# A change to a kernel

A Trainium2 kernel in raw Bass. Each change is traced through the code before it is run; then its result is given, and at the end why.

## The inputs

From the reference program:

~~~python
kernel_name = 'mk_adj_preln_d4_adj_r2_8ca995'
~~~

The reference program's inputs, by name, type and shape:

~~~text
x: float32 [3327, 256]
adj: int32 [3327, 3327]
L0_gnn_W_lin: float32 [256, 256]
L0_gnn_attn_w: float32 [64]
L1_gnn_W: float32 [256, 256]
L2_gnn_WQ: float32 [256, 256]
L2_gnn_WK: float32 [256, 256]
L2_gnn_WV: float32 [256, 256]
L2_gnn_we: float32 [1, 32]
L2_gnn_be: float32 [1]
L3_gnn_W_self: float32 [256, 256]
L3_gnn_b_self: float32 [256]
L3_gnn_W_nb: float32 [256, 256]
L3_gnn_b_nb: float32 [256]
L3_gnn_W_comb: float32 [512, 256]
L3_gnn_b_comb: float32 [256]
~~~

## The kernel

This version passes the check below. Parts that the changes do not touch are left out, as marked.

~~~python
from contextlib import ExitStack
import concourse.bass as bass
from concourse import mybir
F32 = mybir.dt.float32
F16 = mybir.dt.float16
BF16 = mybir.dt.bfloat16
FP8 = mybir.dt.float8e4
I32 = mybir.dt.int32
U16 = mybir.dt.uint16
U8 = mybir.dt.uint8
ALU = mybir.AluOpType
ACT = mybir.ActivationFunctionType
AX = mybir.AxisListType
N = 3327
P = 128
NT = -(-N // P)
NP = NT * P
LAST = N - (NT - 1) * P
D = 256
KC = D // P
HEADS = 8
HD = D // HEADS
# ... lines 23 to 26 left out
WSC = 1024.0
PSC = HSC * WSC
FP8_ONE = 0x38
CH = 512
# ... lines 31 to 33 left out
class Kernel:
# ... lines 35 to 38 left out
    def sem(self, name):
        self.layer_sems.append(self.nc.alloc_semaphore(name=name))
        return self.layer_sems[-1]
# ... lines 42 to 46 left out
    def settle(self, eng):
        eng.sem_inc(self.s_settled, 1)
    def sb(self, ctx, name, shape, dt):
        return ctx.enter_context(self.nc.sbuf_tensor(name, shape, dt))
    def ps(self, ctx, name, shape, dt=F32):
        return ctx.enter_context(self.nc.psum_tensor(name, shape, dt))
    def dram(self, name, shape, dt):
        return self.nc.dram_tensor(name, shape, dt, kind="Internal").ap()
def setup_constants(k, x_dram, attn_w):
    nc = k.nc
    s_x, s_zero, s_ones, s_id, s_cols = (k.sem(n) for n in ("s_x", "s_x_zero", "s_const_ones", "s_identity", "s_attn_cols"))
# ... lines 58 to 88 left out
def transpose_adjacency(k, adj_dram):
    nc = k.nc
    s_rows = [[k.sem(f"s_adj_rows{s}{f}") for f in range(2)] for s in range(2)]
    HALF = NP // 2
    cut = lambda f: slice(f * HALF, (f + 1) * HALF)
    s_used, s_corner, s_tr, s_evac, s_pad = (
        k.sem(n) for n in ("s_adj_used", "s_corner", "s_adj_tr", "s_adj_evac", "s_adj_pad"))
    STEPS = NT // 2 - 1
    with ExitStack() as c:
        rows = k.sb(c, "adj_rows", [P, 2, NP], I32)
# ... lines 99 to 102 left out
        def _(sp):
            sp.wait_ge(s_pad, 1)
            for s in range(2):
                for f in range(2):
                    c1 = N if f else HALF
                    sp.dma_start(rows[:, s, f * HALF:c1], adj_dram[s * P:(s + 1) * P, f * HALF:c1]).then_inc(s_rows[s][f], 16)
            with sp.Fori(0, STEPS - 1) as i:
                for s in range(2):
                    for f in range(2):
                        c1 = N if f else HALF
# ... lines 113 to 115 left out
            for f in range(2):
                c1 = N if f else HALF
# ... lines 118 to 120 left out
            for f in range(2):
                c1 = N if f else HALF
# ... lines 123 to 129 left out
        def _(act):
            def convert(t, s, step):
                act.wait_ge(s_tr, t + 1)
                for f in range(2):
                    act.wait_ge(s_rows[s][f], 16 * (step + 1))
                    nc.scalar.activation(a16[:, s, cut(f)], rows[:, s, cut(f)], ACT.Copy,
                                         accum_out=k.deg[:, f, bass.ds(t, 1)]).then_inc(s_used, 1)
# ... lines 137 to 146 left out
            def transpose(t, s, final=False):
                pe.wait_ge(s_evac, t + 1)
                for f in range(2):
                    if final and f == 1:
                        pe.wait_ge(s_corner, 1)
                    else:
                        pe.wait_ge(s_used, 2 * t + f + 1)
                    for jt in range(f * NT // 2, (f + 1) * NT // 2):
                        last = nc.tensor.transpose(tr[:, s, jt * P:(jt + 1) * P], a16[:, s, jt * P:(jt + 1) * P], k.ident16[:])
                last.then_inc(s_tr, 1)
# ... lines 157 to 162 left out
        def _(dve):
            dve.sem_inc(s_evac, 2)
            def evacuate(t, s):
                dve.wait_ge(s_tr, t + 3)
                nc.vector.tensor_scalar(k.adjT[:, bass.ds(t, 1), :, :].rearrange("p t j i -> p (t j i)").bitcast(U8),
                                        tr[:, s, 0:NP], float(FP8_ONE), None, ALU.mult).then_inc(s_evac, 1)
# ... lines 169 to 175 left out
def normalise(k, tag, hT, weights, h_nat=None, adjT_dram=None, also=None):
# ... lines 177 to 184 left out
    with ExitStack() as c:
        H = k.sb(c, f"{tag}_h", [P, NT, D], F32)
# ... lines 187 to 189 left out
        rt, nb = sm[:, 1, :], sm[:, 5, :]
# ... lines 191 to 206 left out
        def _(dve):
            more("vector_first", dve)
            def factors(half, n):
                t0, t1 = halves[half]
                ve, rt, rs, a, b, nb = (sm[:, i, t0:t1] for i in range(6))
# ... lines 212 to 238 left out
            for i in range(nw):
                dve.wait_ge(s_hi, i + 1)
                wt = weights[i][1]
# ... lines 242 to 257 left out
        def _(act):
# ... lines 259 to 265 left out
            for i in range(nw):
                act.wait_ge(s_tr, i + 1)
                nc.scalar.activation(weights[i][1](0), pt[:, i % NB, :].rearrange("p (k n) -> p k n", k=KC), ACT.Copy,
                                     scale=WSC).then_inc(s_hi, 1)
# ... lines 270 to 317 left out
STEP = 2.0 ** 60
def gat_project(k, hT, w, el_dram, GE):
# ... lines 320 to 326 left out
    with ExitStack() as c:
# ... lines 328 to 369 left out
        def _(act):
            act.wait_ge(s_wa, 1)
            nc.scalar.activation(w[:, 0, :, D:D + 16], pg[:, 0, 0:32].rearrange("p (k n) -> p k n", k=KC), ACT.Copy,
                                 scale=WSC).then_inc(s_wahi, 1)
# ... lines 374 to 381 left out
def gat_factors(k, xv_dram, HC, GE, spare):
# ... lines 383 to 390 left out
    steps = [(f, h) for f in (1, 0) for h in range(HEADS)]
# ... lines 392 to 488 left out
def gat_sums(k, el_dram, xv_dram, HC):
    nc = k.nc
    tag = "b0"
    GN = max(gn for _, gn in GROUPS)
# ... lines 493 to 500 left out
    with ExitStack() as c:
# ... lines 502 to 508 left out
        S = k.sb(c, f"{tag}_S", [P, GN, 2, G1], F32)
# ... lines 510 to 520 left out
        def _(sp):
            sp.wait_ge(k.s_adjT_out, 16)
            for group, (g0, gn) in enumerate(GROUPS):
                with sp.Fori(0, HEADS // 2) as i:
                    for p in range(2):
                        h = 2 * i + p
                        sp.wait_ge(s_y, count(group, h) + 1)
                        for f in range(2):
                            sp.dma_start(xb[:, p, f].rearrange("p t n -> p (t n)"),
                                         xv_dram[f, bass.ds(h, 1)].rearrange("h p n -> p (h n)")).then_inc(s_in[p], 16)
                        sp.dma_start(elr[:, p, 0:gn * P],
                                     el_dram[bass.ds(h, 1), g0 * P:(g0 + gn) * P].to_broadcast([P, gn * P])).then_inc(s_in[p], 16)
                        sp.dma_start(hc[:, p].rearrange("p f t -> p (f t)"),
                                     HC[:, bass.ds(h, 1), 0:2].rearrange("p h f t -> p (h f t)")).then_inc(s_in[p], 16)
        @block.scalar
        def _(act):
# ... lines 537 to 546 left out
            def head(group, h, p, previous):
                n, cols = count(group, h), GROUPS[group][1] * P
                arrived(act, n, p)
                for jt in range(NT):
                    if COPY_AT <= jt < COPY_AT + BANKS and previous:
                        copy_sums(*previous, 1 - p, jt - COPY_AT)
                    if jt in STEP_ACT:
                        step_free(act, n, jt)
                        k.settle(act)
                        nc.scalar.activation(C[:, step_slot(jt)[0], 0:cols], elr[:, p, 0:cols], ACT.Sigmoid,
                                             bias=hc[:, p, 1, jt:jt + 1], scale=STEP, saturate=False).then_inc(s_ca, 1)
            act.sem_inc(s_y, 2)
# ... lines 559 to 572 left out
        def _(dve):
            def combine(group, h, p, stage):
# ... lines 575 to 590 left out
                elif stage == 2:
                    nc.vector.tensor_tensor(Sg[:, :, 0, :], Tg, Sg[:, :, 1, :], ALU.add).then_inc(s_t, 1)
                elif stage == 3:
                    nc.vector.reciprocal(rg, Sg[:, :, 0, HD]).then_inc(s_t, 1)
# ... lines 595 to 597 left out
                else:
                    xs = k.X[:, g0:g0 + gn, bass.ds(h * HD, HD)]
                    nc.vector.tensor_tensor(xs, xs, Tg[:, :, 0:HD], ALU.add).then_inc(s_use, 1)
            def head(group, h, p, previous):
# ... lines 602 to 604 left out
                for jt in range(NT):
# ... lines 606 to 612 left out
                    for tiles, done in ((STEP_ACT, s_ca), (STEP_DVE, s_cd)):
                        if jt in tiles:
                            dve.wait_ge(done, n * len(tiles) + tiles.index(jt) + 1)
                    dve.wait_ge(s_mm, n * NT + jt + 1)
                    nc.vector.tensor_tensor(words(B[:, slot(p, jt)], gn), words(C[:, step_slot(jt)[0]], gn),
                                            k.adjT[:, g0:g0 + gn, jt, :].bitcast(I32), ALU.bitwise_and).then_inc(s_sel, 1)
            dve.sem_inc(s_use, 2)
            dve.sem_inc(s_t, 2 * TS)
            dve.sem_inc(s_sel, NT)
# ... lines 622 to 625 left out
        def _(pe):
            pe.sem_inc(s_mm, RING)
# ... lines 628 to 669 left out
CT = 2
# ... lines 671 to 675 left out
    same = [j for j in range(NC) if in_ring(j, ring) == in_ring(jp, ring)]
# ... lines 677 to 687 left out
def cosine_project(k, hT, w, WnT, WHhi, WHlo, rcol, r_dram):
    nc = k.nc
    s_w, s_hi, s_lo, s_sm, s_sq, s_rt, s_rT, s_out, s_row, s_T, s_tp, s_th, s_tl = (
        k.sem(f"s_p1_{n}") for n in ("w", "hi", "lo", "sm", "sq", "rt", "rT", "out", "row", "T", "tp", "th", "tl"))
# ... lines 692 to 694 left out
    with ExitStack() as c:
# ... lines 696 to 705 left out
        s_rr = [k.sem(f"s_p1_rr{i}") for i in range(2)]
        @block.sync
        def _(sp):
# ... lines 709 to 711 left out
            for m, (c0, cn) in enumerate(CHUNKS):
                if m >= 2:
                    sp.wait_ge(s_T, 2 * (m - 1))
                sp.dma_start(rrow[:, m % 2, 0:cn], r_dram[c0:c0 + cn].unsqueeze(0).to_broadcast([P, cn])).then_inc(s_rr[m % 2], 16)
# ... lines 716 to 736 left out
        def _(act):
            for t in range(NT):
                act.wait_ge(s_w, t + 1)
                nc.scalar.activation(WHhi[:, t, 0:D], pw[:, t % NB, 0:D], ACT.Copy, scale=WHSC / PSC).then_inc(s_hi, 1)
                if t >= 2:
                    act.wait_ge(s_sq, t - 1)
                nc.scalar.activation(junk[:, t % 2, :], pw[:, t % NB, 0:D], ACT.Square, scale=1.0 / PSC,
                                     accum_out=n2[:, t:t + 1]).then_inc(s_sq, 1)
# ... lines 745 to 747 left out
            nc.scalar.activation(rT[:], pr[0:NT, 0:P], ACT.Copy).then_inc(s_rT, 1)
            for j, (m, c0, cn) in enumerate(slots):
                act.wait_ge(s_T, j + 1)
                nc.scalar.activation(WnT[:, 0, m, c0:c0 + cn], T[:, j % 3, 0:cn], ACT.Copy).then_inc(s_th, 1)
        @block.vector
        def _(dve):
# ... lines 754 to 767 left out
            nc.vector.tensor_scalar(sm[:, 3, :], sm[:, 3, :], -0.5, 1.5, ALU.mult, ALU.add).then_inc(s_sm, 1)
# ... lines 769 to 773 left out
            def low(j):
                m, c0, cn = slots[j]
# ... lines 776 to 788 left out
def cosine_attend(k, WnT, WHhi, WHlo, rcol, r_dram, adjT_dram, spare):
    nc = k.nc
    s_q, s_ln, s_cf, s_dot, s_t, s_e, s_em, s_hi, s_lo, s_mm, s_rd, s_x, s_own = (
        k.sem(f"s_c1_{n}") for n in ("q", "ln", "cf", "dot", "t", "e", "em", "hi", "lo", "mm", "rd", "x", "own"))
    s_in = [k.sem(f"s_c1_in{i}") for i in range(2)]
# ... lines 794 to 799 left out
    with ExitStack() as c:
# ... lines 801 to 815 left out
        s_c = k.sem("s_c1_shift")
        block = c.enter_context(nc.Block())
        @block.sync
        def _(sp):
            def chunk(c, q, last):
                sp.wait_ge(s_em, (c + 1) * NC)
                sp.dma_start(mv[:, q].rearrange("p a k n -> p (a k) n"),
                             WnT[:, :, :, bass.ds(c * CW, CW)].rearrange("p a k n -> p (a k) n")).then_inc(s_in[q], 16)
                sp.dma_start(rr[:, q, :], r_dram[bass.ds(c * CW, CW)].unsqueeze(0).to_broadcast([P, CW])).then_inc(s_in[q], 16)
                sp.dma_start(ad[:, q].rearrange("p t j i -> p t (j i)").bitcast(U8),
                             adjT_dram[bass.ds(c * CT, CT)].rearrange("t p n -> p t n").bitcast(U8)).then_inc(s_in[q], 16)
            over_chunks(sp, chunk)
        def arrived(eng, c, q):
            eng.wait_ge(s_in[q], 24 * (c - q) + 48)
        @block.gpsimd
        def _(pool):
            nc.gpsimd.memset(shift[:], ESHIFT).then_inc(s_c, 1)
            def chunk(c, q, last):
# ... lines 834 to 836 left out
                for jp in range(NC):
                    for j in range(2):
                        ins = nc.gpsimd.tensor_scalar(Q[q][:, jp, j * CW:(j + 1) * CW], rr[:, q, :],
                                                      rcol[:, 1, 2 * jp + j:2 * jp + j + 1], 1.0, ALU.mult, ALU.add)
                    ins.then_inc(s_q, 1)
            over_chunks(pool, chunk)
        @block.scalar
        def _(act):
            act.sem_inc(s_cf, 2 * NC)
            act.wait_ge(s_c, 1)
            def factor(c, q, jp):
                first = isinstance(c, int) and c == 0
                if jp == 0 or first and jp == EARLY:
                    j0, j1 = (jp, NC if jp else EARLY) if first else (0, NC)
                    act.wait_ge(s_q, c * NC + j1)
                    nc.scalar.activation(Q[q][:, j0:j1], Q[q][:, j0:j1], ACT.Ln).then_inc(s_ln, 1)
                    act.wait_ge(s_ln, 1 if first and jp == 0 else c + 2)
                act.wait_ge(s_t, c * NC + prior_use(jp, RC))
                nc.scalar.activation(CF[:, in_ring(jp, RC), :], Q[q][:, jp, :], ACT.Exp, scale=-1.0).then_inc(s_cf, 1)
            def weight(c, q, jp):
                act.wait_ge(s_t, c * NC + jp + 1 + NC)
                act.wait_ge(s_em, (c + 1) * NC + prior_use(jp, RE))
                nc.scalar.activation(E[:, in_ring(jp, RE), :], T[:, in_ring(jp, RT), :], ACT.Exp, scale=1.0 / (NSC * NSC),
                                     bias=shift[:, 0:1]).then_inc(s_e, 1)
# ... lines 861 to 870 left out
            with act.Fori(0, NC // 2 - 1) as i:
# ... lines 872 to 876 left out
        def _(dve):
            dve.sem_inc(s_t, NC)
            dve.sem_inc(s_em, 2 * NC)
            dve.sem_inc(s_x, 2)
# ... lines 881 to 885 left out
            def select(c, q, jp):
                dve.wait_ge(s_e, c * NC + jp + 1 + NC)
                dve.wait_ge(s_lo, c * NC + prior_use(jp, RM))
                k.settle(dve)
# ... lines 890 to 900 left out
            def finish(c, q):
# ... lines 902 to 904 left out
                for t in range(CT):
                    xs = k.X[:, bass.ds(c * CT + t, 1), :].rearrange("p t d -> p (t d)")
                    ins = nc.vector.scalar_tensor_tensor(xs, pa[:, q, t, 0:D], rden[:, q, t:t + 1], xs, ALU.mult, ALU.add)
                ins.then_inc(s_x, 1)
            def chunk(c, q, last, first=False):
                arrived(dve, c, q)
                for t in range(CT):
                    own = ad[:, q, t, bass.ds(c * CT + t, 1), :].rearrange("p t i -> p (t i)").bitcast(I32)
                    ins = nc.vector.tensor_tensor(own, own, k.ident8[:].bitcast(I32), ALU.bitwise_or)
                ins.then_inc(s_own, 1)
                dve.wait_ge(s_own, c + 1)
                for jp in range(NC):
                    if jp == FINISH_AT and not first:
# ... lines 918 to 924 left out
                    elif not first:
                        low(c - 1, 1 - q, NC - 1)
                    high(c, q, jp)
            dve.sem_inc(s_lo, NC)
            sim(0, 0, 0)
            chunk(0, 0, False, True)
            with dve.Fori(0, NC // 2 - 1) as i:
# ... lines 932 to 938 left out
        def _(pe):
            pe.sem_inc(s_mm, NC)
            pe.sem_inc(s_e, NC)
# ... lines 942 to 951 left out
            def sums(c, q, jp):
                if jp == 0:
                    pe.wait_ge(s_x, c + 1)
                pe.wait_ge(s_lo, c * NC + jp + 1 + NC)
                for j in range(2):
                    jt = 2 * jp + j
                    for t in range(CT):
                        col = j * CW + t * P
                        first, final = jt == 0, jt == NT - 1
                        hi, lo = EH[:, in_ring(jp, RS), col:col + P], EL[:, in_ring(jp, RS), col:col + P]
                        nc.tensor.matmul(pa[:, q, t, 0:D + 1], hi, WHhi[:, jt, :], start=first, stop=False, skip_group_check=True)
                        nc.tensor.matmul(pa[:, q, t, 0:D], hi, WHlo[:, jt, :], start=False, stop=False, skip_group_check=True)
                        last = nc.tensor.matmul(pa[:, q, t, 0:D + 1], lo, WHhi[:, jt, :], start=False, stop=final, skip_group_check=True)
                last.then_inc(s_mm, 1)
            def chunk(c, q, last):
                for jp in range(NC):
                    ahead = step_ahead(c, q, jp, DOTS_AHEAD, last)
                    if ahead:
                        dots(*ahead)
                    sums(c, q, jp)
            for jp in range(DOTS_AHEAD):
                dots(0, 0, jp)
            over_chunks(pe, chunk)
def layer1(k, ap, adjT_dram):
    with ExitStack() as c:
        r_dram = k.dram("r_dram", (NP,), F32)
        w = k.sb(c, "w_cos", [P, 2, KC, D], F16)
        rcol = k.sb(c, "rcol", [P, 2, NT], F32)
        k.ident8 = k.sb(c, "ident8", [P, P], FP8)
        hT = k.sb(c, "hT1", [P, 2 * KC * NP], F16)
        hTv = hT[:].rearrange("p (a k n) -> p a k n", a=2, k=KC)
        normalise(k, "n1", hTv, [(ap["L1_gnn_W"], lambda part: w[:, part, :, :])])
        WnT = k.sb(c, "WnT", [P, 2, KC, NP], F16)
        WHhi = k.sb(c, "WHhi", [P, NT, D + 1], F16)
        WHlo = k.sb(c, "WHlo", [P, NT, D], F16)
        cosine_project(k, hTv, w, WnT, WHhi, WHlo, rcol, r_dram)
        cosine_attend(k, WnT, WHhi, WHlo, rcol, r_dram, adjT_dram, hT[:])
KROWS = 3 * HD + 2
QKSC = 1024.0
SHARP = 2.0 ** 20
MASK = 2.0 ** 60
SCH = 4
SW = NP // SCH
# ... lines 995 to 1001 stand in the diff
        k.sem(f"s_p2_{n}") for n in ("in", "v", "vh", "vl", "p", "T", "hi", "lo", "we", "be", "st"))
    prods = hi_lo_products(KC)
    NB = 3
    slots = [(s, m, c0, cn) for s in range(2) for m in range(KC) for c0, cn in CHUNKS]
    with ExitStack() as c:
        T = k.sb(c, "p2_T", [P, 3, CH], F32)
        we = k.sb(c, "p2_we", [P, 2], F32)
        beh = k.sb(c, "p2_beh", [KROWS, 1], F16)
        pv = k.ps(c, "p2_pv", [P, NB, CH])
        pt = k.ps(c, "p2_pt", [P, NB, CH])
        block = c.enter_context(nc.Block())
        B0 = 3 * HD
        @block.gpsimd
        def _(pool):
            nc.gpsimd.memset(KS[B0:KROWS], QKSC)
        @block.sync
        def _(sp):
            for q in range(P // HD):
                sp.dma_start(we[q * HD:(q + 1) * HD, 0:1], ap["L2_gnn_we"].rearrange("o d -> d o")).then_inc(s_in, 16)
            sp.dma_start(be[B0:KROWS, 0:1], ap["L2_gnn_be"].unsqueeze(0).to_broadcast([2, 1])).then_inc(s_in, 16)
            for s, src in ((0, KT), (1, QT)):
                for m in range(KC):
                    sp.wait_ge(s_lo, len(CHUNKS) * (s * KC + m + 1))
                    for q in range(4):
                        for r in range(3):
                            part = (0, 0, 1)[r] if s == 0 else (0, 1, 0)[r]
                            rows = slice(r * HD, (r + 1) * HD)
                            dst = KS[rows, 4 * m + q, :] if s == 0 else q_dram[rows, 4 * m + q, :]
                            sp.dma_start(dst, src[q * HD:(q + 1) * HD, part, m, :]).then_inc(s_st, 16)
            sp.wait_ge(s_st, 16 * 2 * HEADS * 3)
        @block.vector
        def _(dve):
            dve.wait_ge(s_in, 16 * (P // HD + 1))
            nc.vector.tensor_scalar(we[:, 1:2], we[:, 0:1], QKSC, None, ALU.mult).then_inc(s_we, 1)
            nc.vector.tensor_scalar(be[B0:KROWS, 1:2], be[B0:KROWS, 0:1], QKSC, None, ALU.mult).then_inc(s_be, 1)
            dve.wait_ge(s_be, 1)
            nc.vector.tensor_copy(beh[B0:KROWS], be[B0:KROWS, 1:2]).then_inc(s_be, 1)
            dve.wait_ge(s_be, 2)
            nc.vector.tensor_tensor(be[B0:KROWS, 2:3], beh[B0:KROWS], k.ident[B0:KROWS, B0 + 1:B0 + 2], ALU.mult).then_inc(s_be, 1)
            dve.wait_ge(s_be, 3)
            nc.vector.tensor_tensor(be[B0:KROWS, 3:4], be[B0:KROWS, 1:2], be[B0:KROWS, 2:3], ALU.subtract).then_inc(s_be, 1)
            dve.wait_ge(s_we, 1)
            def low(j):
                s, m, c0, cn = slots[j]
                dst = (KT, QT)[s]
                dve.wait_ge(s_hi, j + 1)
                nc.vector.tensor_tensor(dst[:, 1, m, c0:c0 + cn], T[:, j % 3, 0:cn], dst[:, 0, m, c0:c0 + cn],
                                        ALU.subtract).then_inc(s_lo, 1)
            for j, (s, m, c0, cn) in enumerate(slots):
# ... lines 1051 to 1053 left out
                if s == 0:
                    nc.vector.tensor_scalar(T[:, j % 3, 0:cn], pt[:, j % NB, 0:cn], HD ** -0.5 * QKSC / PSC, we[:, 1:2],
                                            ALU.mult, ALU.add).then_inc(s_T, 1)
                else:
                    nc.vector.tensor_scalar(T[:, j % 3, 0:cn], pt[:, j % NB, 0:cn], QKSC / PSC, None, ALU.mult).then_inc(s_T, 1)
                if j >= 1:
                    low(j - 1)
            low(len(slots) - 1)
            for t in range(NT):
                b, e = t // 2, t % 2
                dve.wait_ge(s_vh, t + 1)
                nc.vector.scalar_tensor_tensor(Vhl[:, b, e, :, HD:2 * HD], pv[:, t % NB, 0:D].rearrange("p (h d) -> p h d", d=HD),
                                               QKSC / HEADS / PSC, Vhl[:, b, e, :, 0:HD], ALU.mult, ALU.subtract).then_inc(s_vl, 1)
        @block.scalar
        def _(act):
            for j, (s, m, c0, cn) in enumerate(slots):
                act.wait_ge(s_T, j + 1)
                nc.scalar.activation((KT, QT)[s][:, 0, m, c0:c0 + cn], T[:, j % 3, 0:cn], ACT.Copy).then_inc(s_hi, 1)
            for t in range(NT):
                act.wait_ge(s_v, t + 1)
                nc.scalar.activation(Vhl[:, t // 2, t % 2, :, 0:HD], pv[:, t % NB, 0:D].rearrange("p (h d) -> p h d", d=HD),
                                     ACT.Copy, scale=QKSC / HEADS / PSC).then_inc(s_vh, 1)
        @block.tensor
        def _(pe):
            for j, (s, m, c0, cn) in enumerate(slots):
                if j >= NB:
                    pe.wait_ge(s_T, j - NB + 1)
                for n, (kc, a, b) in enumerate(prods):
                    last = nc.tensor.matmul(pt[:, j % NB, 0:cn], w[:, 1 - s, a, kc, m * P:(m + 1) * P], hT[:, b, kc, c0:c0 + cn],
                                            start=(n == 0), stop=(n == len(prods) - 1))
                last.then_inc(s_p, 1)
            for t in range(NT):
                blk, e = t // 2, t % 2
                if t >= NB:
                    pe.wait_ge(s_vl, t - NB + 1)
                for n, (kc, a, b) in enumerate(prods):
# ... lines 1090 to 1117 stand in the diff
        ps = k.ps(c, "h2_ps", [P, 2, 2, CH])
# ... lines 1119 to 1301 stand in the diff
        KS = k.sb(c, "KS", [KROWS, HEADS, NP], F16)
        be = k.sb(c, "be", [KROWS, 4], F32)
        Vhl = k.sb(c, "Vhl", [P, NB2, 2, HEADS, 2 * HD], F16)
        with ExitStack() as c1:
            w = k.sb(c1, "w_hard", [P, 3, 2, KC, D], F16)
            hT = k.sb(c1, "hT2", [P, 2, KC, NP], F16)
            part_of = lambda i: lambda part: w[:, i, part, :, :]
            normalise(k, "n2", hT, [(ap[f"L2_gnn_W{n}"], part_of(i)) for i, n in enumerate("QKV")])
            QT = k.sb(c1, "QT", [P, 2, KC, NP], F16)
            KT = k.sb(c1, "KT", [P, 2, KC, NP], F16)
            hard_project(k, ap, hT, w, QT, KT, KS, Vhl, be, q_dram)
        hard_attend(k, ap["adj"], KS, Vhl, be, q_dram)
def mean_weights(k, c, ap, m, bias, ideg_dram):
    nc = k.nc
    s_in, s_tr, s_cp, s_bb, s_mm, s_hi, s_deg, s_rT, s_out, s_b = (
        k.sem(f"s_w3_{n}") for n in ("in", "tr", "cp", "bb", "mm", "hi", "deg", "rT", "out", "b"))
    raw = k.sb(c, "w3_raw", [P, 2, KC, D], F32)
    wt = k.sb(c, "w3_t", [P, 2, KC, D], F32)
    comb = k.sb(c, "w3_comb", [P, 2, KC, D], F32)
    bcol = k.sb(c, "w3_bcol", [P, 2, KC], F32)
    bb = k.sb(c, "w3_bb", [P, 2, KC, P], F32)
    bc = k.sb(c, "w3_bc", [P, D], F32)
    dg = k.sb(c, "w3_deg", [P, 2, NT], F32)
    dT = k.sb(c, "w3_degT", [NT, P], F32)
    pt = k.ps(c, "w3_pt", [P, 2, CH])
    pm = k.ps(c, "w3_pm", [P, 2, CH])
    pd, pb = pm[:, 1, :], pt[:, 0, :]
    srcs = [(ap["L3_gnn_W_self"], ap["L3_gnn_b_self"]), (ap["L3_gnn_W_nb"], ap["L3_gnn_b_nb"])]
    LOADS = 2 * (1 + KC) + 2
    def on_sync(sp):
        for s, (w, b) in enumerate(srcs):
# ... lines 1333 to 1341 left out
    def vector_first(dve):
        nc.vector.tensor_tensor(dg[:, 1, :], k.deg[:, 0, :], k.deg[:, 1, :], ALU.add).then_inc(s_deg, 1)
# ... lines 1344 to 1350 left out
    def vector_last(dve):
# ... lines 1352 to 1356 left out
        nc.vector.tensor_tensor(bias[:], pb[:, 0:D], bc[:], ALU.add)
    def tensor_first(pe):
# ... lines 1359 to 1367 left out
        for s in range(2):
# ... lines 1369 to 1371 left out
            for kn in range(KC):
                for kc in range(KC):
                    last = nc.tensor.matmul(pm[:, s, kn * D:(kn + 1) * D], wt[:, s, kc, kn * P:(kn + 1) * P], comb[:, s, kc, :],
# ... lines 1375 to 1382 left out
    def scalar_first(act):
        act.wait_ge(s_tr, 1)
        nc.scalar.activation(dT[:], pd[0:NT, 0:P], ACT.Copy).then_inc(s_rT, 1)
    def scalar_mid(act):
        for s in range(2):
            act.wait_ge(s_tr, s + 2)
            nc.scalar.activation(wt[:, s].rearrange("p k n -> p (k n)"), pt[:, s, :], ACT.Copy).then_inc(s_cp, 1)
    def scalar_last(act):
        for s in range(2):
            act.wait_ge(s_mm, s + 1)
            nc.scalar.activation(m[:, 0, s], pm[:, s, :].rearrange("p (k n) -> p k n", k=KC), ACT.Copy, scale=WSC).then_inc(s_hi, 1)
# ... lines 1394 to 1396 left out
def mean_aggregate(k, hT, Hn, m, bias, ideg_dram, adjT_dram, out_dram):
    nc = k.nc
    s_agg, s_T, s_hi, s_lo, s_mm, s_t, s_x, s_ideg, s_st = (
        k.sem(f"s_m3_{n}") for n in ("agg", "T", "hi", "lo", "mm", "t", "x", "ideg", "st"))
    s_in = [k.sem(f"s_m3_in{i}") for i in range(2)]
    prods = hi_lo_products(KC)
    with ExitStack() as c:
        ad = k.sb(c, "m3_ad", [P, 2, CT, NT, P], FP8)
        idr = k.sb(c, "m3_ideg", [P, NP], F32)
# ... lines 1406 to 1408 left out
        pa = k.ps(c, "m3_pa", [P, 2, KC, CH])
        po = k.ps(c, "m3_po", [P, 2, CT, D])
        block = c.enter_context(nc.Block())
        @block.sync
        def _(sp):
            def load(c, q):
                sp.wait_ge(s_agg, c + 1)
                sp.dma_start(ad[:, q].rearrange("p t j i -> p t (j i)").bitcast(U8),
                             adjT_dram[bass.ds(c * CT, CT)].rearrange("t p n -> p t n").bitcast(U8)).then_inc(s_in[q], 16)
            def store(c):
                sp.wait_ge(s_x, c + 1)
                sp.dma_start(out_dram[bass.ds(c * CW, CW), :].rearrange("(t p) d -> p t d", p=P),
                             k.X[:, bass.ds(c * CT, CT), :]).then_inc(s_st, 16)
            load(0, 0)
            sp.dma_start(idr[:], ideg_dram.unsqueeze(0).to_broadcast([P, NP])).then_inc(s_ideg, 16)
            load(1, 1)
            with sp.Fori(0, NC // 2 - 1) as i:
                for q in range(2):
                    load(2 * i + 2 + q, q)
                    store(2 * i + q)
            load(NC - 1, 0)
            store(NC - 3)
            store(NC - 2)
            sp.wait_ge(s_x, NC)
            sp.dma_start(out_dram[(NT - 2) * P:(NT - 1) * P, :], k.X[:, NT - 2, :]).then_inc(s_st, 16)
            sp.dma_start(out_dram[(NT - 1) * P:N, :], k.X[0:LAST, NT - 1, :]).then_inc(s_st, 16)
            sp.wait_ge(s_st, 16 * (NC + 1))
        @block.tensor
        def _(pe):
            pe.sem_inc(s_agg, 2)
            pe.sem_inc(s_mm, 2)
            def sums(c, q):
                pe.wait_ge(s_in[q], 8 * (c - q) + 16)
                pe.wait_ge(s_T, c + 1)
                k.settle(pe)
                for kc in range(KC):
                    for jt in range(NT):
                        for a in range(2):
                            last = nc.tensor.matmul(pa[:, q, kc, 0:CW].rearrange("p (t i) -> p t i", t=CT),
                                                    Hn[:, a, jt, kc * P:(kc + 1) * P], ad[:, q, :, jt, :],
                                                    start=(jt == 0 and a == 0), stop=(jt == NT - 1 and a == 1))
                last.then_inc(s_agg, 1)
            def linear(c, q):
                pe.wait_ge(s_lo, c + 3)
                pe.wait_ge(s_t, c + 1)
                for t in range(CT):
                    for n, (kc, a, b) in enumerate(prods):
                        nc.tensor.matmul(po[:, q, t, :], hT[:, a, kc, bass.ds((c * CT + t) * P, P)], m[:, b, 0, kc, :],
                                         start=(n == 0), stop=False)
                    for n, (kc, a, b) in enumerate(prods):
                        last = nc.tensor.matmul(po[:, q, t, :], aT[:, q, a, kc, t * P:(t + 1) * P], m[:, b, 1, kc, :],
# ... lines 1460 to 1469 left out
        def _(act):
            def chunk(c, q, last):
                act.wait_ge(s_T, c + 3)
                act.wait_ge(s_mm, c + 1)
                nc.scalar.activation(aT[:, q, 0], T[:, q], ACT.Copy).then_inc(s_hi, 1)
            over_chunks(act, chunk)
        @block.vector
        def _(dve):
            dve.sem_inc(s_T, 2)
            dve.sem_inc(s_t, 2)
            dve.sem_inc(s_lo, 2)
            dve.wait_ge(s_ideg, 16)
            def means(c, q):
                dve.wait_ge(s_agg, c + 3)
                dve.wait_ge(s_lo, c + 1)
                nc.vector.tensor_tensor(T[:, q], pa[:, q, :, 0:CW],
                                        idr[:, bass.ds(c * CW, CW)].unsqueeze(1).to_broadcast([P, KC, CW]), ALU.mult).then_inc(s_T, 1)
                dve.wait_ge(s_hi, c + 1)
                nc.vector.tensor_tensor(aT[:, q, 1], T[:, q], aT[:, q, 0], ALU.subtract).then_inc(s_lo, 1)
            def result(c, q):
                dve.wait_ge(s_mm, c + 3)
                for t in range(CT):
                    last = nc.vector.scalar_tensor_tensor(R[:, q, t, :], po[:, q, t, :], 1.0 / PSC, bias[:], ALU.mult, ALU.add)
                last.then_inc(s_t, 1)
                dve.wait_ge(s_t, c + 3)
                xs = k.X[:, bass.ds(c * CT, CT), :]
                nc.vector.scalar_tensor_tensor(xs, R[:, q], 0.0, xs, ALU.max, ALU.add).then_inc(s_x, 1)
# ... lines 1497 to 1503 left out
def layer3(k, ap, adjT_dram, out_dram):
    with ExitStack() as c:
# ... lines 1506 to 1509 left out
        bias = k.sb(c, "m3_bias", [P, D], F32)
# ... lines 1511 to 1516 left out
        k.X = k.sb(ctx, "X", [P, NT, D], F32)
        k.ident = k.sb(ctx, "ident", [P, P], F32)
        k.ident16 = k.sb(ctx, "ident16", [P, P], BF16)
# ... lines 1520 to 1550 left out
~~~

## The check

Each version is built for the chip and then run in the instruction-level simulator with its race detector on. The run must end, and the outputs must be finite and agree with the reference within bounds. A version can fail by a data race, a semaphore race, a deadlock, NaN or inf, wrong values, a read of memory that it has not written, or a refusal by the build. The simulator fills memory that was never written with NaN and refuses most reads of bytes that still belong to an earlier tile.

## Change 1, to the kernel above

~~~diff
--- before.py
+++ after.py
@@ -995,7 +995,6 @@
 SB = SW // 2
 NB2 = NP // (2 * P)
 TA = 8
-RESULT_AT = 2
 def hard_project(k, ap, hT, w, QT, KT, KS, Vhl, be, q_dram):
     nc = k.nc
     s_in, s_v, s_vh, s_vl, s_p, s_T, s_hi, s_lo, s_we, s_be, s_st = (
@@ -1090,28 +1089,27 @@
                     nodes = hT[:, a, kc, blk * 2 * P:(blk + 1) * 2 * P].rearrange("p (n e) -> p n e", e=2)[:, :, e]
                     last = nc.tensor.matmul(pv[:, t % NB, 0:D], nodes, w[:, 2, b, kc, :], start=(n == 0), stop=(n == len(prods) - 1))
                 last.then_inc(s_v, 1)
-def over_tiles(eng, tile):
-    with eng.Fori(0, NT // 2 - 1) as i:
-        tile(2 * i, 0, False)
-        tile(2 * i + 1, 1, False)
-    tile(NT - 2, 0, False)
-    tile(NT - 1, 1, True)
-def head_ahead(i, q, h, d, last):
-    if h + d < HEADS:
-        return i, q, h + d
-    return None if last else (i + 1, 1 - q, h + d - HEADS)
+LAST_ROWS = ((0, LAST),)
+OFF_PARTS = 4
+OFF_AT = 3
+RESULT_AT = 3
+SHARPER = 2.0 ** 20
+ONE_PAIR = float(FP8_ONE * 257)
 def hard_attend(k, adj_dram, KS, Vhl, be, q_dram):
     nc = k.nc
-    s_pad, s_nb, s_sc, s_tt, s_mx, s_hA, s_hB, s_trA, s_trB, s_evA, s_evB, s_av, s_x, s_r, s_be = (
-        k.sem(f"s_h2_{n}") for n in ("pad", "nb", "sc", "tt", "mx", "hA", "hB", "trA", "trB", "evA", "evB", "av", "x", "r", "be"))
+    s_pad, s_nb, s_sc, s_tt, s_mx, s_hA, s_gap, s_hB, s_trA, s_trB, s_evA, s_evB, s_av, s_x, s_r, s_be = (
+        k.sem(f"s_h2_{n}") for n in ("pad", "nb", "sc", "tt", "mx", "hA", "gap", "hB", "trA", "trB", "evA", "evB", "av", "x", "r", "be"))
     s_rows = [k.sem(f"s_h2_rows{i}") for i in range(2)]
     s_q = [k.sem(f"s_h2_q{i}") for i in range(2)]
+    G = NT * HEADS
+    CA = TA * 2 * P
     with ExitStack() as c:
         rows = k.sb(c, "h2_rows", [P, 2, NP], I32)
         off = k.sb(c, "h2_off", [P, 2, NP], F32)
         S = k.sb(c, "h2_S", [P, 2, NP], F32)
-        H = k.sb(c, "h2_H", [P, 2 * NP], FP8)
-        HT = k.sb(c, "h2_HT", [P, 2 * NP], FP8)
+        gap = k.sb(c, "h2_gap", [P, NP - CA], F32)
+        H = k.sb(c, "h2_H", [P, 2, NP], FP8)
+        HT = k.sb(c, "h2_HT", [P, 2, NP], FP8)
         QS = k.sb(c, "h2_QS", [KROWS, 2, HEADS, P], F16)
         mx = k.sb(c, "h2_mx", [P, 2, SCH], F32)
         nmx = k.sb(c, "h2_nmx", [P, 2], F32)
@@ -1119,183 +1117,179 @@
         pT = k.ps(c, "h2_pT", [P, 2, 1024], BF16)
         po = k.ps(c, "h2_po", [P, 2, CH])
         block = c.enter_context(nc.Block())
-        g_of = lambda i, h: i * HEADS + h
         @block.sync
         def _(sp):
-            def load(i, s):
-                sp.wait_ge(s_nb, i + 1)
-                k.settle(sp)
-                sp.dma_start(rows[:, s, 0:N], adj_dram[bass.ds(i * P, P), :]).then_inc(s_rows[s], 16)
-                load_q(i, s)
-            def load_q(i, s):
-                sp.wait_ge(s_x, i + 1)
-                k.settle(sp)
-                sp.dma_start(QS[0:3 * HD, s], q_dram[:, :, bass.ds(i * P, P)]).then_inc(s_q[s], 16)
+            def load(i):
+                if i >= 2:
+                    sp.wait_ge(s_nb, OFF_PARTS * (i - 1))
+                if i < NT - 1:
+                    sp.dma_start(rows[:, i % 2, 0:N], adj_dram[i * P:(i + 1) * P, :]).then_inc(s_rows[i % 2], 16)
+                else:
+                    sp.wait_ge(s_pad, 2)
+                    for p0, p1 in LAST_ROWS:
+                        sp.dma_start(rows[p0:p1, i % 2, 0:N], adj_dram[i * P + p0:i * P + p1, :]).then_inc(s_rows[i % 2], 16)
+                if i >= 2:
+                    sp.wait_ge(s_x, i - 1)
+                sp.dma_start(QS[0:3 * HD, i % 2], q_dram[:, :, i * P:(i + 1) * P]).then_inc(s_q[i % 2], 16)
             sp.wait_ge(s_pad, 1)
-            with sp.Fori(0, NT // 2 - 1) as i:
-                load(2 * i, 0)
-                load(2 * i + 1, 1)
-            load(NT - 2, 0)
-            sp.wait_ge(s_pad, 2)
-            sp.dma_start(rows[0:LAST, 1, 0:N], adj_dram[(NT - 1) * P:N, :]).then_inc(s_rows[1], 16)
-            load_q(NT - 1, 1)
+            for i in range(NT):
+                load(i)
         @block.gpsimd
         def _(pool):
             nc.gpsimd.memset(rows[:, :, N:NP], 0).then_inc(s_pad, 1)
-            pool.sem_inc(s_nb, 2)
-            def offsets(i, s):
-                pool.wait_ge(s_rows[s], 8 * (i - s) + 16)
-                pool.wait_ge(s_x, i + 1)
-                k.settle(pool)
-                nc.gpsimd.tensor_scalar(off[:, s, :], rows[:, s, :], -1.0, MASK, ALU.add, ALU.mult).then_inc(s_nb, 1)
+            def offsets(i, part):
+                c0, c1 = part * NP // OFF_PARTS, (part + 1) * NP // OFF_PARTS
+                if part == 0:
+                    loads = i // 2 + (1 if i < NT - 1 else len(LAST_ROWS))
+                    pool.wait_ge(s_rows[i % 2], 16 * loads)
+                    if i >= 2:
+                        pool.wait_ge(s_tt, SCH * HEADS * (i - 1))
+                nc.gpsimd.tensor_scalar(off[:, i % 2, c0:c1], rows[:, i % 2, c0:c1], -1.0, MASK, ALU.add, ALU.mult).then_inc(s_nb, 1)
+            def not_hot(g):
+                pool.wait_ge(s_mx, g + 1)
+                if g >= 1:
+                    pool.wait_ge(s_hB, g)
+                nc.gpsimd.tensor_scalar(gap[:], S[:, g % 2, CA:NP], nmx[:, g % 2:g % 2 + 1], -SHARPER,
+                                        ALU.add, ALU.mult).then_inc(s_gap, 1)
+                pool.wait_ge(s_gap, g + 1)
+                if g >= 2:
+                    pool.wait_ge(s_trB, g - 1)
+                nc.gpsimd.tensor_scalar(H[:, g % 2, CA:NP].bitcast(U8), gap[:], float(FP8_ONE), 0.0,
+                                        ALU.min, ALU.max).then_inc(s_hB, 1)
             pool.wait_ge(s_pad, 1)
-            with pool.Fori(0, NT // 2 - 1) as i:
-                offsets(2 * i, 0)
-                offsets(2 * i + 1, 1)
-            pool.wait_ge(s_nb, NT)
-            nc.gpsimd.memset(rows[96:P, 1, :], 0).then_inc(s_pad, 1)
-            pool.wait_ge(s_pad, 2)
-            offsets(NT - 2, 0)
-            offsets(NT - 1, 1)
+            for part in range(OFF_PARTS):
+                offsets(0, part)
+            for g in range(G):
+                i, h = g // HEADS, g % HEADS
+                not_hot(g)
+                if i == NT - 2 and h == 0:
+                    pool.wait_ge(s_nb, OFF_PARTS * (NT - 1))
+                    pool.wait_ge(s_hB, g + 1)
+                    nc.gpsimd.memset(rows[96:P, (NT - 1) % 2, :], 0).then_inc(s_pad, 1)
+                    pool.wait_ge(s_pad, 2)
+                if i + 1 < NT and OFF_AT <= h < OFF_AT + OFF_PARTS:
+                    offsets(i + 1, h - OFF_AT)
         @block.tensor
         def _(pe):
-            pe.sem_inc(s_trA, 2)
-            pe.sem_inc(s_trB, 2)
-            pe.sem_inc(s_av, 2)
-            def scores(i, q, h, chunks):
-                for ch in chunks:
-                    if h == 0 and ch == 0:
+            def scores(g, ch):
+                if g >= G:
+                    return
+                i, h = g // HEADS, g % HEADS
+                if h == 0 and ch == 0:
+                    if i == 0:
                         pe.wait_ge(s_be, 1)
-                        pe.wait_ge(s_q[q], 8 * (i - q) + 16)
-                    pe.wait_ge(s_tt, g_of(i, h) * SCH + ch + 1)
-                    for b in range(2):
-                        c0 = ch * SW + b * SB
-                        last = nc.tensor.matmul(ps[:, ch % 2, b, 0:SB], QS[:, q, h, :], KS[:, h, c0:c0 + SB], start=True, stop=True)
-                    last.then_inc(s_sc, 1)
-            def transposes(i, q, h):
-                g = g_of(i, h)
-                for part, (b0, b1), written, free, done in ((0, (0, TA), s_hA, s_evA, s_trA), (1, (TA, NB2), s_hB, s_evB, s_trB)):
-                    pe.wait_ge(written, g + 3)
-                    pe.wait_ge(free, g + 1)
-                    for b in range(b0, b1):
-                        src = H[:, (h % 2) * NP + b * 2 * P:(h % 2) * NP + (b + 1) * 2 * P].bitcast(BF16)
-                        last = nc.tensor.transpose(pT[:, part, (b - b0) * P:(b - b0 + 1) * P], src, k.ident16[:])
-                    last.then_inc(done, 1)
-            def sums(i, q, h):
-                g = g_of(i, h)
-                if h == 0:
-                    pe.wait_ge(s_x, i + 1)
-                pe.wait_ge(s_evA, g + 2)
-                pe.wait_ge(s_evB, g + 2)
-                k.settle(pe)
-                wt = HT[:, (h % 2) * NP:(h % 2 + 1) * NP].rearrange("p (b i e) -> p b i e", b=NB2, e=2)
-                for b in range(NB2):
+                    pe.wait_ge(s_q[i % 2], 16 * (i // 2 + 1))
+                if g * SCH + ch >= 2:
+                    pe.wait_ge(s_tt, g * SCH + ch - 1)
+                for b in range(2):
+                    c0 = ch * SW + b * SB
+                    last = nc.tensor.matmul(ps[:, ch % 2, b, 0:SB], QS[:, i % 2, h, :], KS[:, h, c0:c0 + SB], start=True, stop=True)
+                last.then_inc(s_sc, 1)
+            def transposes_a(g):
+                pe.wait_ge(s_hA, g + 1)
+                if g >= 1:
+                    pe.wait_ge(s_evA, g)
+                for b in range(TA):
+                    last = nc.tensor.transpose(pT[:, 0, b * P:(b + 1) * P], H[:, g % 2, b * 2 * P:(b + 1) * 2 * P].bitcast(BF16),
+                                               k.ident16[:])
+                last.then_inc(s_trA, 1)
+            def transposes_b(g):
+                pe.wait_ge(s_hB, g + 1)
+                if g >= 1:
+                    pe.wait_ge(s_evB, g)
+                for b in range(TA, NB2):
+                    last = nc.tensor.transpose(pT[:, 1, (b - TA) * P:(b - TA + 1) * P],
+                                               H[:, g % 2, b * 2 * P:(b + 1) * 2 * P].bitcast(BF16), k.ident16[:])
+                last.then_inc(s_trB, 1)
+            def sums(g, b0, b1):
+                i, h = g // HEADS, g % HEADS
+                if b0 == 0:
+                    if h == 0 and i >= 2:
+                        pe.wait_ge(s_x, i - 1)
+                    pe.wait_ge(s_evA, g + 1)
+                    pe.wait_ge(s_evB, g + 1)
+                wt = HT[:, g % 2, :].rearrange("p (b i e) -> p b i e", b=NB2, e=2)
+                for b in range(b0, b1):
                     for e in range(2):
-                        last = nc.tensor.matmul(po[:, q, h * 2 * HD:(h + 1) * 2 * HD], wt[:, b, :, e], Vhl[:, b, e, h, :],
+                        last = nc.tensor.matmul(po[:, i % 2, h * 2 * HD:(h + 1) * 2 * HD], wt[:, b, :, e], Vhl[:, b, e, h, :],
                                                 start=(b == 0 and e == 0), stop=(b == NB2 - 1 and e == 1), skip_group_check=True)
-                last.then_inc(s_av, 1)
-            def steps(i, q, h, last):
-                s1, s2, s3 = (head_ahead(i, q, h, d, last) for d in (1, 2, 3))
-                if s2:
-                    scores(*s2, range(1, 3))
-                sums(i, q, h)
-                if s2:
-                    scores(*s2, range(3, SCH))
-                if s3:
-                    scores(*s3, range(1))
-                if s1:
-                    transposes(*s1)
-            scores(0, 0, 0, range(SCH))
-            scores(0, 0, 1, range(SCH))
-            scores(0, 0, 2, range(1))
-            transposes(0, 0, 0)
-            over_tiles(pe, lambda i, q, last: [steps(i, q, h, last) for h in range(HEADS)])
+                if b1 == NB2:
+                    last.then_inc(s_av, 1)
+            for ch in range(SCH):
+                scores(0, ch)
+            scores(1, 0)
+            scores(1, 1)
+            for g in range(G + 2):
+                scores(g + 1, 2)
+                if 1 <= g <= G:
+                    transposes_b(g - 1)
+                scores(g + 1, 3)
+                if g >= 2:
+                    sums(g - 2, 0, 7)
+                scores(g + 2, 0)
+                if g >= 2:
+                    sums(g - 2, 7, NB2)
+                scores(g + 2, 1)
+                if g < G:
+                    transposes_a(g)
         @block.scalar
         def _(act):
-            act.sem_inc(s_hA, 2)
-            act.sem_inc(s_hB, 2)
-            act.sem_inc(s_evA, 1)
-            def weights(i, q, h):
-                g = g_of(i, h)
+            def weights(g):
                 act.wait_ge(s_mx, g + 1)
-                for (c0, c1), free, done in (((0, TA * 2 * P), s_trA, s_hA), ((TA * 2 * P, NP), s_trB, s_hB)):
-                    act.wait_ge(free, g + 1)
-                    k.settle(act)
-                    nc.scalar.activation(H[:, (h % 2) * NP + c0:(h % 2) * NP + c1], S[:, h % 2, c0:c1], ACT.Exp,
-                                         bias=nmx[:, h % 2:h % 2 + 1], scale=1.0, saturate=False).then_inc(done, 1)
-            def evacuate(i, q, h):
-                g = g_of(i, h)
-                act.wait_ge(s_trA, g + 3)
-                act.wait_ge(s_av, g + 1)
-                dst = HT[:, (h % 2) * NP:(h % 2) * NP + TA * 2 * P]
-                nc.scalar.activation(dst.bitcast(U16), pT[:, 0, :].bitcast(U16), ACT.Copy).then_inc(s_evA, 1)
-            def steps(i, q, h, last):
-                weights(i, q, h)
-                evacuate(i, q, h)
-            over_tiles(act, lambda i, q, last: [steps(i, q, h, last) for h in range(HEADS)])
+                if g >= 2:
+                    act.wait_ge(s_trA, g - 1)
+                nc.scalar.activation(H[:, g % 2, 0:CA], S[:, g % 2, 0:CA], ACT.Exp, bias=nmx[:, g % 2:g % 2 + 1], scale=1.0,
+                                     saturate=False).then_inc(s_hA, 1)
+            def evacuate(g):
+                act.wait_ge(s_trA, g + 1)
+                if g >= 2:
+                    act.wait_ge(s_av, g - 1)
+                nc.scalar.activation(HT[:, g % 2, 0:CA].bitcast(U16), pT[:, 0, :].bitcast(U16), ACT.Copy).then_inc(s_evA, 1)
+                act.wait_ge(s_trB, g + 1)
+                nc.scalar.activation(HT[:, g % 2, CA:NP].bitcast(U16), pT[:, 1, 0:(NB2 - TA) * P].bitcast(U16), ACT.Copy,
+                                     scale=-1.0, bias=ONE_PAIR).then_inc(s_evB, 1)
+            for g in range(G):
+                weights(g)
+                if g >= 1:
+                    evacuate(g - 1)
+            evacuate(G - 1)
         @block.vector
         def _(dve):
             nc.vector.tensor_copy(QS[3 * HD:KROWS].rearrange("p s h n -> p (s h n)"),
                                   be[3 * HD:KROWS, 3:4].to_broadcast([2, 2 * HEADS * P])).then_inc(s_be, 1)
-            dve.sem_inc(s_tt, 2)
-            dve.sem_inc(s_evB, 1)
-            dve.sem_inc(s_x, 2)
-            def maxima(i, q, h, chunks):
-                g = g_of(i, h)
-                for ch in chunks:
-                    if h == 0 and ch == 0:
-                        dve.wait_ge(s_nb, i + 3)
-                    if ch == 0:
-                        dve.wait_ge(s_hA, g + 1)
-                    if ch == 2:
-                        dve.wait_ge(s_hB, g + 1)
-                    dve.wait_ge(s_sc, g * SCH + ch + 1)
-                    k.settle(dve)
-                    two = lambda x: x.rearrange("p (b n) -> p b n", b=2)
-                    nc.vector.tensor_tensor_reduce(out=two(S[:, h % 2, ch * SW:(ch + 1) * SW]), in0=ps[:, ch % 2, :, 0:SB],
-                                                   in1=two(off[:, q, ch * SW:(ch + 1) * SW]), scale=SHARP, scalar=-3e38,
-                                                   op0=ALU.add, op1=ALU.max, accum_out=mx[:, h % 2, ch:ch + 1]).then_inc(s_tt, 1)
-            def maximum(i, q, h):
-                dve.wait_ge(s_tt, (g_of(i, h) + 1) * SCH + 2)
-                nc.vector.tensor_reduce(nmx[:, h % 2:h % 2 + 1], mx[:, h % 2, :], AX.X, ALU.max, negate=True).then_inc(s_mx, 1)
-            def evacuate(i, q, h):
-                g = g_of(i, h)
-                dve.wait_ge(s_trB, g + 3)
-                dve.wait_ge(s_av, g + 1)
-                dst = HT[:, (h % 2) * NP + TA * 2 * P:(h % 2 + 1) * NP]
-                nc.vector.tensor_scalar(dst.bitcast(I32), pT[:, 1, 0:(NB2 - TA) * P].bitcast(I32), 0, None,
-                                        ALU.bitwise_or).then_inc(s_evB, 1)
-            def result(i, q):
-                dve.wait_ge(s_av, i * HEADS + HEADS + 2)
-                xs = k.X[:, bass.ds(i, 1), :].rearrange("p t (h d) -> p (t h) d", d=HD)
-                both = po[:, q, :].rearrange("p (h a d) -> p h a d", a=2, d=HD)
+            two = lambda x: x.rearrange("p (b n) -> p b n", b=2)
+            def maxima(g, ch):
+                i, h = g // HEADS, g % HEADS
+                if h == 0 and ch == 0:
+                    dve.wait_ge(s_nb, OFF_PARTS * (i + 1))
+                if g >= 2 and ch == 0:
+                    dve.wait_ge(s_hA, g - 1)
+                if g >= 2 and ch == 2:
+                    dve.wait_ge(s_gap, g - 1)
+                dve.wait_ge(s_sc, g * SCH + ch + 1)
+                nc.vector.tensor_tensor_reduce(out=two(S[:, g % 2, ch * SW:(ch + 1) * SW]), in0=ps[:, ch % 2, :, 0:SB],
+                                               in1=two(off[:, i % 2, ch * SW:(ch + 1) * SW]), scale=SHARP, scalar=-3e38,
+                                               op0=ALU.add, op1=ALU.max, accum_out=mx[:, g % 2, ch:ch + 1]).then_inc(s_tt, 1)
+            def maximum(g):
+                dve.wait_ge(s_tt, (g + 1) * SCH)
+                nc.vector.tensor_reduce(nmx[:, g % 2:g % 2 + 1], mx[:, g % 2, :], AX.X, ALU.max, negate=True).then_inc(s_mx, 1)
+            def result(i):
+                dve.wait_ge(s_av, (i + 1) * HEADS)
+                xs = k.X[:, i, :].rearrange("p (h d) -> p h d", d=HD)
+                both = po[:, i % 2, :].rearrange("p (h a d) -> p h a d", a=2, d=HD)
                 nc.vector.scalar_tensor_tensor(xs, both[:, :, 0, :], 1.0 / QKSC, xs, ALU.mult, ALU.add).then_inc(s_r, 1)
                 dve.wait_ge(s_r, i + 1)
                 nc.vector.scalar_tensor_tensor(xs, both[:, :, 1, :], 1.0 / QKSC, xs, ALU.mult, ALU.add).then_inc(s_x, 1)
-            def steps(i, q, h, last, first=False):
-                s1, s2 = (head_ahead(i, q, h, d, last) for d in (1, 2))
-                if s1:
-                    maxima(*s1, range(1, SCH))
-                if s2:
-                    maxima(*s2, range(1))
-                if s1:
-                    maximum(*s1)
-                evacuate(i, q, h)
-                if h == RESULT_AT and not first:
-                    result(i - 1, 1 - q)
-            maxima(0, 0, 0, range(SCH))
-            maxima(0, 0, 1, range(1))
-            maximum(0, 0, 0)
-            for h in range(HEADS):
-                steps(0, 0, h, False, True)
-            with dve.Fori(0, NT // 2 - 1) as i:
-                for h in range(HEADS):
-                    steps(2 * i + 1, 1, h, False)
-                for h in range(HEADS):
-                    steps(2 * i + 2, 0, h, False)
-            for h in range(HEADS):
-                steps(NT - 1, 1, h, True)
-            result(NT - 1, 1)
+            maxima(0, 0)
+            for g in range(G):
+                for ch in range(1, SCH):
+                    maxima(g, ch)
+                if g + 1 < G:
+                    maxima(g + 1, 0)
+                maximum(g)
+                if g % HEADS == RESULT_AT and g > HEADS:
+                    result(g // HEADS - 1)
+            result(NT - 1)
 def layer2(k, ap):
     with ExitStack() as c:
         q_dram = k.dram("q_dram", (3 * HD, HEADS, NP), F16)
~~~

### Trace

1. Hunks in order.
 - `RESULT_AT = 2` goes; later it is 3.
 - `over_tiles` and `head_ahead` go. `LAST_ROWS`, `OFF_PARTS`, `OFF_AT`, `SHARPER`, `ONE_PAIR` and semaphore `s_gap` come.
 - Buffer `gap` [128, 1280] fp32 is new. `H` and `HT` become [P, 2, NP].
 - All `Fori` loops of `hard_attend` are unrolled. The primed increments become `if g >= ...` guards, and the `k.settle` calls go.
 - gpsimd now writes `H[CA:NP]` with inverted bits. ScalarE evacuates both `pT` halves, the second with scale -1 and bias `ONE_PAIR`.

2. Constants: NT=26, NP=3328, LAST=127, NB2=13, CA=2048, SW=832, SB=416, G=208. The names `over_tiles` and `head_ahead` have no other printed use.

3. SBUF bytes per partition.
 - Outer: KS 53248, Vhl 26624, X 26624, ident 512, ident16 256, be 16, deg about 208.
 - Inner: rows, off and S are 3×26624=79872, gap 5120, H and HT 13312, QS 4096, mx and nmx 40.
 - Total is 209928. The Trainium skill's SBUF page gives 224 KiB less 16 KiB, about 208 KiB, so about 2,900 remain. Further whole-kernel tensors may sit in left-out lines; the printed ones fit.

4. PSUM: ps has 4 banks, pT 2 and po 2, eight in all. PE writes `ps[:, ch % 2]` for chunk k after `s_tt >= k-1`, so chunk k-2 has been read. For k=2 the wait is 1. `pT` half A is rewritten after `s_evA >= g`, and half B after `s_evB >= g`. Same-bank accesses are ordered.

5. Does `S` get overwritten early? `maxima(g, 0)` waits `s_hA >= g-1`, so ScalarE's read for g-2 is complete. Chunk 2 covers 1664..2496 and crosses CA; it also waits `s_gap >= g-1`, which is Pool's read of S for g-2. The second Pool op reads only `gap`, so `s_gap` suffices. `nmx[g%2]` has the same two readers and both are covered. `mx[g%2]` is read by `maximum(g-2)`, which `s_hA >= g-1` implies through `s_mx`.

6. `maximum(g)` waits `s_tt >= 4(g+1)` with one later increment, from `maxima(g+1, 0)`, already issued. All increments come from VectorE, whose queue the skill's PSUM page calls strict FIFO, so the count names the first 4(g+1) operations.

7. `gap` and `H`: `not_hot(g)` waits `s_hB >= g` before rewriting gap. It waits `s_gap >= g+1` before reading it, and `s_trB >= g-1` before writing `H[g%2, CA:]`. ScalarE waits `s_trA >= g-1` for the low part. For g=0 and 1 the halves are fresh. `HT[g%2]` is written after `s_av >= g-1`, meaning sums g-2 are done, and the half B evacuation follows that wait on the same engine.

8. Are the values right? S+nmx is 0 at the maximum and negative elsewhere. Times -2^20 and clamped to [0,56] it gives 0 for hot and 56 for others. Non-neighbours reach about 2^80, finite in fp32. The -0 case becomes byte 0. After the transpose a u16 word is 0, 0x38, 0x3800 or 0x3838. `ONE_PAIR` = 56·257 = 14392 = 0x3838, and 14392-v flips each byte exactly in fp32. Column 3327 has zero rows, so it is not hot and ends as 0. Can a near tie land between 0 and 56? S already carries 2^20 and the projection scales, so one ulp of S times 2^20 exceeds 56 unless S is below about 2^9. That is negligible beside the exponential already used for half A.

9. Operands: Pool reads SBUF only, with a [P,1] pointer and an immediate, a form `cosine_attend` also uses. ScalarE reads PSUM as U16 and writes SBUF. ACTIVATE takes immediate scale and bias according to the skill's ScalarE page. `pT[:, 1, 0:640]` is exactly the 5 transposed blocks.

10. Loads: `load(i)` waits `s_nb >= 4(i-1)`, so all four parts of offsets(i-2) are done. Pool waits 16·(i//2+1): i=1 gives 16, i=3 gives 32, i=25 gives 208, which is 13 loads of slot 1. Only one load per slot is in flight, because the next needs offsets that waited for the previous. The q load waits `s_x >= i-1`, after which no score of tile i-2 reads `QS[i%2]`. `off[i%2]` waits `s_tt >= 32(i-1)`, all of tile i-2.

11. Last tile: at g=192 Pool waits `s_nb >= 100`. Offsets 0..24 have been issued by g=190, so this is met. Then it clears rows 96..127 of slot 1 and brings `s_pad` to 2. Sync writes rows 0..126 only after that, and row 127 stays zero. offsets(25, 0) comes at g=195 and waits 208.

12. Deadlock at the start: PE issues scores(0,0)..(1,1) with waits up to `s_tt >= 4`. At g=0 scores(1,2) needs 5, from `maxima(1, 0)`, whose score is issued. scores(1,3), (2,0), (2,1) need 6, 7, 8, from maxima(1,1..3), which wait for no evacuation. transposes_a(0) needs `weights(0)`, which needs maximum(0). At g=1 scores(2,2) needs 9, from maxima(2,0), which waits `s_hA >= 1`. transposes_b(0) needs not_hot(0). transposes_a(1) needs `s_evA >= 1`, from evacuate(0), behind weights(1) and maximum(1). All are available.

13. Middle trip g: transposes_b(g-1) needs evB of g-2, and that needs trB of g-2 from iteration g-1. transposes_a(g) needs evacuate(g-1) half A, behind weights(g), behind `maximum(g)`, whose scores(g+1,0) came at iteration g-1. sums(g-2) needs evacuate(g-2). No cycle appears.

14. Tile boundary, i=2: scores(16,0) at PE g=14 needs q(2), after result(0) at VectorE g=11, which waits `s_av >= 8`, reached at PE g=9. `maxima(16, 0)` at VectorE step 15 needs `s_nb >= 12`. Pool issues the last part after not_hot(14), which needs only maximum(14). Sync's load(3) rows wait behind q(2) but are needed only at Pool g=19.

15. End: PE runs g=208 (transposes_b(207), sums(206)) and g=209 (sums(207)), so `s_av` is 208. result(24) runs at g=203 and result(25) follows with wait 208. `g > HEADS` excludes only g=3. sums for i>=2 at h=0 wait `s_x >= i-1` before reusing po.

16. Removed `settle` calls only increment `s_settled`. Its consumer, if any, is in left-out lines and is not judged. All data orders above use their own waits.

17. Weighing: no fault found. The riskiest new access is Pool's read of `S[:, g%2, CA:NP]` against the chunk 2 rewrite, closed by `dve.wait_ge(s_gap, g - 1)`. Residual risk is the SBUF margin of about 2,900 bytes and the unseen lines. The forecast is a pass.

Verdict before the run: it passes the check (chance of passing: 83 in 100).

### Result

The version passed the check.

## Why change 1 passed

A near version failed with a data race:

~~~text
RaceCondition: Serialization hazard (Pool instruction with Q7 core 6 writing SBUF partitions 96-111 then Pool instruction with Q7 core 0 writing SBUF partitions 96-111): the earlier instruction is Pool instruction #1479 and engine Pool is only synchronized with Pool instructions through #1478 when the current instruction issues; two Q7 cores both reading, or both writing, the same 16 SBUF partitions at the same time can corrupt data and hang the Pool engine (seen on trn2 hardware). Make the Pool engine wait for the earlier instruction's completion before it issues the current one.
Earlier instruction:
[cut]
~~~

From that version to this one:

~~~diff
--- before.py
+++ after.py
@@ -1164,6 +1164,8 @@
                 not_hot(g)
                 if i == NT - 2 and h == 0:
-                    pool.wait_ge(s_nb, OFF_PARTS * (NT - 2))
+                    pool.wait_ge(s_nb, OFF_PARTS * (NT - 1))
+                    pool.wait_ge(s_hB, g + 1)
                     nc.gpsimd.memset(rows[96:P, (NT - 1) % 2, :], 0).then_inc(s_pad, 1)
+                    pool.wait_ge(s_pad, 2)
                 if i + 1 < NT and OFF_AT <= h < OFF_AT + OFF_PARTS:
                     offsets(i + 1, h - OFF_AT)
~~~

The easiest place to break is the Pool stream at g=192. Full-height Pool operations start at partition 0, so core 6 serves partitions 96-111. `nc.gpsimd.memset(rows[96:P, (NT - 1) % 2, :], 0)` starts at 96, so core 0 serves those same partitions. The message supplies the rule: two Q7 cores must not both write the same 16 partitions without a completion wait between them.

The near version waited only for `OFF_PARTS * (NT - 2)` = 96. Its message has core 6 writing first, then core 0, with Pool synchronized one instruction short. The earlier instruction is likely the `H` write that ends `not_hot(192)`: its own `s_gap` wait covers the operation before it, and nothing covered it.

This version adds `pool.wait_ge(s_hB, g + 1)`, count 193, which that `H` write itself completes. It also raises the `s_nb` wait to 100, every offsets part issued so far (tiles 0 to 24).

Behind the memset the roles swap. `not_hot(193)` writes `gap` on all partitions, and its waits on `s_mx` and `s_hB` say nothing of the memset; `pool.wait_ge(s_pad, 2)` closes that side. The message reports only the first side; a version lacking only the `s_pad` wait was not run.

On a chip. No chip run of this version is shown, and a pass in the simulator leaves that open.

The trace in hindsight. The forecast was right. Two steps misstate a detail that does not change the forecast: step 8 as given below, and step 14, where `not_hot(14)` needs more than maximum(14), since it also waits `s_hB >= 14` and `s_trB >= 13`. The latter comes from transposes_b(12) at PE g=13, so no cycle follows. The deciding point is missing, though: step 11 checks the waits at g=192 only for the bytes of `rows` and for order against the sync load. It quotes the count of 100 but neither the `s_hB` wait nor Pool's own wait on `s_pad`, and it never asks which Q7 core serves partitions 96-111. Step 17 therefore names a different riskiest access, `S` against `s_gap`, which does hold. Step 8 gives 2^80 for non-neighbours; that is `S`, and the product with `-SHARPER` reaches about 2^100, still finite in fp32. The pass settles the SBUF margin of step 3 and, for the simulator, the near ties of step 8 and the unseen consumer of `s_settled` in step 16. Steps 3 and 16 leaned on left-out lines.

To carry over. When a change puts a Pool instruction starting at a nonzero partition among full-height Pool instructions, map each one's Q7 cores from its start partition, and check that Pool waits for completion both before and after it, even where the buffers differ.
